# A change to a kernel

A Trainium2 kernel in raw Bass. Each change is traced through the code before it is run; then its result is given, and at the end why.

## The inputs

From the reference program:

~~~python
kernel_name = 'mk_prb_d1_jaxref_r8_34d001'
_drawn_inputs = setup_inputs
def setup_inputs(seed: int=0):
    np.random.seed(seed)
    _w = jnp.asarray
    def _L0_attn_setup():
        import jax, jax.numpy as jnp
        import numpy as np
        B, T, D = (1, 256, 512)
        H, G = (32, 8)
        HD = D // H
        REP = H // G
        KV_DIM = 2 * HD * G
        key = jax.random.key(seed)
        k0, k1, k2, k3 = jax.random.split(key, 4)
        x = jax.random.normal(k0, (B, T, D), dtype=jnp.float32)
        Wq = jax.random.normal(k1, (D, D), dtype=jnp.float32) * 0.02
        Wkv = jax.random.normal(k2, (D, KV_DIM), dtype=jnp.float32) * 0.02
        Wo = jax.random.normal(k3, (D, D), dtype=jnp.float32) * 0.02
        bo = jnp.zeros((D,), dtype=jnp.float32)
        return {'x': x, 'Wq': Wq, 'Wkv': Wkv, 'Wo': Wo, 'bo': bo}
    _L0_attn_in = _L0_attn_setup()
    def _L0_ffn_setup():
        import jax, jax.numpy as jnp
        import numpy as np
        H = 512
        I = 256
        E = 16
        TOPK = 4
        SI = 256
        key = jax.random.key(seed)
        ks = jax.random.split(key, 9)
        s = 0.02
        return {'hidden_states': jax.random.normal(ks[0], (2, 256, H), dtype=jnp.float32), 'gate_w': jax.random.normal(ks[1], (E, H), dtype=jnp.float32) * s, 'bias': jnp.zeros((E,), dtype=jnp.float32), 'Wg': jax.random.normal(ks[2], (E, I, H), dtype=jnp.float32) * s, 'Wu': jax.random.normal(ks[3], (E, I, H), dtype=jnp.float32) * s, 'Wd': jax.random.normal(ks[4], (E, H, I), dtype=jnp.float32) * s, 'Sg': jax.random.normal(ks[5], (SI, H), dtype=jnp.float32) * s, 'Su': jax.random.normal(ks[6], (SI, H), dtype=jnp.float32) * s, 'Sd': jax.random.normal(ks[7], (H, SI), dtype=jnp.float32) * s}
    _L0_ffn_in = _L0_ffn_setup()
    _d = {'L0_attn_x': _L0_attn_in['x'], 'L0_attn_Wq': _L0_attn_in['Wq'], 'L0_attn_Wkv': _L0_attn_in['Wkv'], 'L0_attn_Wo': _L0_attn_in['Wo'], 'L0_attn_bo': _L0_attn_in['bo'], 'L0_ffn_gate_w': _L0_ffn_in['gate_w'], 'L0_ffn_bias': _L0_ffn_in['bias'], 'L0_ffn_Wg': _L0_ffn_in['Wg'], 'L0_ffn_Wu': _L0_ffn_in['Wu'], 'L0_ffn_Wd': _L0_ffn_in['Wd'], 'L0_ffn_Sg': _L0_ffn_in['Sg'], 'L0_ffn_Su': _L0_ffn_in['Su'], 'L0_ffn_Sd': _L0_ffn_in['Sd']}
    _x0 = _d['L0_attn_x']
    _d['L0_attn_x'] = jax.random.normal(jax.random.fold_in(jax.random.key(seed), 1), (4, 256, 512), dtype=_x0.dtype)
    del _x0
    return _d
def setup_inputs(seed=0):
    import zlib
    import numpy as np
    out = dict(_drawn_inputs(seed))
    spreads = {'L0_attn_bo': (0.0, 0.1), 'L0_ffn_bias': (0.0, 0.53)}
    factors = {'L0_attn_Wq': 8.0,
     'L0_ffn_gate_w': 4.329,
     'L0_ffn_Wg': 3.313,
     'L0_ffn_Wu': 3.262,
     'L0_ffn_Wd': 3.241}
    for name, (base, spread) in spreads.items():
        noise = np.random.default_rng([zlib.crc32(name.encode()), seed]).standard_normal(out[name].shape)
        drawn = base * np.exp(spread * noise) if base else spread * noise
        out[name] = jnp.asarray(drawn.astype(out[name].dtype))
    for name, factor in factors.items():
        out[name] = (out[name] * factor).astype(out[name].dtype)
    return out
~~~

## The kernel

This version passes the check below. Parts that the changes do not touch are left out, as marked.

~~~python
from contextlib import ExitStack
import concourse.bass as bass
from concourse import mybir
F32 = mybir.dt.float32
F32R = mybir.dt.float32r
BF16 = mybir.dt.bfloat16
F16 = mybir.dt.float16
I32 = mybir.dt.int32
ALU = mybir.AluOpType
ACT = mybir.ActivationFunctionType
AX = mybir.AxisListType
P = 128
B, T, D = 4, 256, 512
NTOK = B * T
NT = NTOK // P
KD = D // P
H, G = 32, 8
HD = D // H
REP = H // G
QT = T // P
NE, TOPK, FI = 16, 4, 256
FK = FI // P
NSLOT = (TOPK * NTOK + (NE - TOPK) + NE * (P - 1)) // P
BESIDE = ((0, 1), (2,), (3,), (4, 5), (6,), (7, 8), (9,), (10, 11))
SPS = sum(len(s) for s in BESIDE)
assert B * SPS == NSLOT + 1 and SPS % 2 == 0
NCOL = 1 + NSLOT
WCOLS = KD * 2 * FI + FK * D
GUC = KD * 2 * FI
PARTS = (slice(0, GUC), slice(GUC, WCOLS))
HALVES = (slice(0, GUC // 2), slice(GUC // 2, GUC))
STEPS = HALVES + PARTS[1:]
VG = G * HD + NE
TERMS = ((0, 0), (1, 0), (2, 0), (0, 1), (1, 1), (0, 2))
QROWS = len(TERMS) * HD
MROWS = 2
VCOL = 3 * HD + 1
QF = H * HD // P
UNITS = 2 + 2 * B
EARLY = 4
MAXIMA_AT = {2: 0, 3: 1, 4: 2, 5: 3}
SHARED = 1
SCALE = HD ** -0.5
BIG = 1.0e30
EPS = 1e-5
class Steps:
    def __init__(self, eng, sem):
        self.eng, self.sem, self.n = eng, sem, 0
    def did(self, instruction):
        instruction.then_inc(self.sem, 1)
        self.n += 1
    def wait(self):
        self.eng.wait_ge(self.sem, self.n)
def block_program(nc, x, wqk, wvg, wo, bo, ebias, wexp, out):
    xn_rows = nc.dram_tensor("xn_rows", [NTOK + P, D], F32, kind="Internal").ap()
    q_parts = nc.dram_tensor("q_parts", [B, HD, 3, H, T], BF16, kind="Internal").ap()
    k_parts = nc.dram_tensor("k_parts", [HD, 3, G, NTOK], BF16, kind="Internal").ap()
    ctx = ExitStack()
    with ctx:
        def sb(name, shape, dt):
            return ctx.enter_context(nc.sbuf_tensor(name, shape, dt))
        def sem(name):
            return ctx.enter_context(nc.semaphore(name))
# ... lines 64 to 67 left out
        wqk_sb = sb("wqk_sb", [P, KD, (H + G) * HD], F32)
# ... lines 69 to 87 left out
        xgT = sb("xgT", [P, 2, 2, KD, P], F32R)
        th = sb("th", [P, 2, FI], F32)
        zh = sb("zh", [P, FI], F32)
        zz = sb("zz", [P, 2, FI], F32)
        zT = sb("zT", [P, 2, 2, FK, P], F32R)
# ... lines 93 to 105 left out
        negmT = sb("negmT", [MROWS * QT * H // 2, P], BF16)
# ... lines 107 to 123 left out
        where = sb("where", [P, 3, NCOL], I32)
# ... lines 125 to 144 left out
        q_packs = (q_pack[:, :, :], xT[:, :, :].rearrange("p k n -> p (k n)").bitcast(BF16).rearrange("p (h t) -> p h t", h=H))
        k_packs = (k_pack[:, :, :], wqk_sb[:, :, :].rearrange("p k n -> p (k n)")[:, 0:G * T // 2].bitcast(BF16)
                   .rearrange("p (g t) -> p g t", g=G))
        val = vg_sb[:, :, 0:G * HD].rearrange("p t (g d) -> p t g d", g=G)
        val_part = [v_pack[:, :, :, c * HD:(c + 1) * HD] for c in range(3)]
        psum = ctx.enter_context(nc.psum_tensor("psum", [P, 8, 512], F32))
        def bank(i, cols=512):
            return psum[:, i, 0:cols]
        def sems(names):
# ... lines 154 to 164 left out
        w_ready, w_high, w_low = (w_ready_high_low[i:i + 2] for i in (0, 2, 4))
# ... lines 166 to 175 left out
        y_out = [sem(f"y_out{i}") for i in range(2)]
        xn_stored = [sem(f"xn_stored{i}") for i in range(2)]
        parts_out = [sem(f"parts_out{i}") for i in range(2)]
        packed = [sem(f"packed{i}") for i in range(2)]
        packed_next, ones_next = sem("packed_next"), sem("ones_next")
        def arrivals(e):
            return e // 2 + 1 + e % 2
        PACK = 6 * 16
# ... lines 184 to 186 left out
            return 32 + 32 * (u // 2)
        def unit_bank(u):
            return min(u, 3) if u != EARLY else 0
        U1 = NT + 1
        GU, XT, DN, PV = 5, 6, 7, 4
        ZB, NM = 3, PV
        WO = (PV, 3)
        TRB = (0, 1, GU, XT)
        block = ctx.enter_context(nc.Block())
        def pack_half(eng, half, b):
            heads = slice(H // 2 * half, H // 2 * (half + 1))
            groups = slice(G // 2 * half, G // 2 * (half + 1))
            for part, (first, terms) in enumerate(((0, 3), (3, 2), (5, 1))):
                rows = slice(HD * first, HD * (first + terms))
                eng.dma_start(q_pack[rows, heads, :].rearrange("r h t -> r (h t)"),
                              q_parts[b, :, 0:terms, heads, :].rearrange("r c h t -> r c (h t)")).then_inc(packed[half], 16)
                eng.dma_start(k_pack[rows, groups, :].rearrange("r c t -> r (c t)"),
                              k_parts[:, part, 2 * b + half, :].rearrange("r (a n) -> r a n", a=1)
                              .broadcast_to([HD, terms, NTOK])).then_inc(packed[half], 16)
        def pack_one(eng, i, b):
            part, first, terms = ((0, 0, 3), (1, 3, 2), (2, 5, 1))[i // 2]
            rows = slice(HD * first, HD * (first + terms))
            if i % 2 == 0:
                eng.dma_start(q_packs[b % 2][rows].rearrange("r h t -> r (h t)"),
                              q_parts[b, :, 0:terms, :, :].rearrange("r c h t -> r c (h t)")).then_inc(packed_next, 16)
            else:
                eng.dma_start(k_packs[b % 2][rows].rearrange("r c t -> r (c t)"),
                              k_parts[:, part, 2 * b:2 * b + 2, :].rearrange("r (c a) n -> r c (a n)", c=1)
                              .broadcast_to([HD, terms, 2 * NTOK])).then_inc(packed_next, 16)
# ... lines 216 to 294 left out
        def _(pool):
# ... lines 296 to 367 left out
            def rows_of(s):
                return bass.IndirectOffsetOnAxis(ap=tab[:, s + 1, 0:1].bitcast(I32), axis=0)
# ... lines 370 to 378 left out
                for block_ in (first, second):
                    nc.gpsimd.affine_select(out=block_, in_=block_, compare_op=ALU.is_ge, fill=0.0, base=0,
                                            pattern=[[0, REP], [1, P]], channel_multiplier=-1).then_inc(masked, 1)
            def add_rows(b, j):
                s, par = SPS * b + (j - 1), 1 - j % 2
                pool.wait_ge(y_sb, s + 3)
                pool.wait_ge(y_out[1 - par], 8 * SPS * b + 16 * ((j + 1) // 2 + 1))
                if j == 0:
                    pool.wait_ge(att_out, 16 * b + 16)
                nc.gpsimd.indirect_dma_start(out=out, out_offset=rows_of(s), in_=ysb[:, par, :], in_offset=None,
                                             compute_op=ALU.add).then_inc(y_out[par], 16)
            def down_low(place, number):
                pool.wait_ge(w_high[1], number)
                nc.gpsimd.tensor_tensor(wsplit[:, place, 1, PARTS[1]], wraw[:, place, PARTS[1]],
                                        wsplit[:, place, 0, PARTS[1]].bitcast(F32), ALU.subtract).then_inc(w_low[1], 1)
            def first_in(s):
                return pool.value_load(where[0:1, 2, s + 1:s + 2], min_val=0, max_val=NE)
            def down_low_of(number):
                with pool.If(number > 0):
                    down_low(bass.ds((number + 1) % 2, 1), number)
                pool.end_ifs()
            def add_attention(b):
                pool.wait_ge(att_sb, QT * b + (QT + 1))
                pool.wait_ge(y_out[0], 8 * SPS * b + (8 * SPS + 16))
                pool.dma_start(out[T * b:T * (b + 1), :].rearrange("(t p) d -> p t d", p=P), att[:, :, :],
                               accum_op=ALU.add).then_inc(att_out, 16)
            def sequence(b, last):
                for g in range(G):
                    causal(b, g)
                    for j in BESIDE[g]:
                        if not (last and j + 3 >= SPS - 1):
                            gather(SPS * b + (j + 3), 1 - j % 2, SPS * b + (j + 2))
                        s = SPS * b + j
                        if 0 < s < NSLOT:
                            down_low_of(first_in(s))
                        add_rows(b, j)
                add_attention(b)
            pool.wait_ge(proj_ps, UNITS)
            pool.wait_ge(lo_done, UNITS)
            nc.gpsimd.memset(k_packs[1][QROWS:P], 1.0).then_inc(ones_next, 1)
            gather(0, 0, None)
            gather(1, 1, None)
            gather(2, 0, 1)
            pool.wait_ge(ones_next, 1)
            down_low(0, 1)
            pool.wait_ge(att_out, 16)
            for each in stored:
                pool.wait_ge(each, 8 * NT)
# ... lines 427 to 430 left out
        def _(act):
            S = nc.scalar.activation
# ... lines 433 to 460 left out
            def high_part(u):
                act.wait_ge(proj_ps, u + 1)
                if u >= 2:
                    act.wait_ge(parts_out[u % 2], units_out(u - 2))
                S(parts[:, 0, unit_parts(u), :], bank(unit_bank(u)).rearrange("p (f t) -> p f t", f=2),
                  ACT.Copy).then_inc(hi_done, 1)
            def middle_part(u):
                act.wait_ge(rem_done, u + 1)
                S(parts[:, 1, unit_parts(u), :], rest[u % 2].rearrange("p (f t) -> p f t", f=2),
                  ACT.Copy).then_inc(mid_done, 1)
            ws_high_part(2)
            for u in range(EARLY):
                high_part(u)
                middle_part(u)
            def tanh(n, par):
                act.wait_ge(gu_ps, n + 1 - (n >= U1) if isinstance(n, int) else n)
                if not isinstance(n, int) or n >= 2:
                    act.wait_ge(z_done, n - 1)
                S(th[:, par, :], bank(GU, FI), ACT.Tanh, scale=0.5).then_inc(th_done, 1)
            def z_high(n, par, source=ZB):
                act.wait_ge(zt_ps, n + 1)
                S(zT[:, par, 0, :, :], bank(source, FI).rearrange("p (k n) -> p k n", k=FK),
                  ACT.Copy).then_inc(zt_high, 1)
            def x_high(s, par):
                act.wait_ge(xt_ps, s + 1)
                S(xgT[:, par, 0, :, :], bank(XT).rearrange("p (k n) -> p k n", k=KD), ACT.Copy).then_inc(xt_high, 1)
            def weights_high(place, number, cols, part):
                act.wait_ge(w_ready[part], number)
                S(wsplit[:, place, 0, cols], wraw[:, place, cols], ACT.Copy).then_inc(w_high[part], 1)
            def first_in(s):
                return act.value_load(where[0:1, 2, s + 1:s + 2], min_val=0, max_val=NE)
            def gate_up_high(number):
                with act.If(number > 0):
                    place = bass.ds((number + 1) % 2, 1)
                    weights_high(place, number, HALVES[0], 0)
                    weights_high(place, number, HALVES[1], 0)
                act.end_ifs()
            def down_high(number):
                with act.If(number > 0):
                    weights_high(bass.ds((number + 1) % 2, 1), number, PARTS[1], 1)
                act.end_ifs()
            def y_evac(b, j):
                s, par = SPS * b + (j - 1), 1 - j % 2
                act.wait_ge(dn_ps, s + (U1 + 1))
                act.wait_ge(y_out[par], 8 * SPS * b + 16 * (j // 2 + 1))
                S(ysb[:, par, :], bank(DN), ACT.Copy, scale=tab[:, s + 1, 1:2]).then_inc(y_sb, 1)
            def minus_maxima(idx, half):
                act.wait_ge(nmT_ps, idx + 1)
                S(negmT[:, :], psum[0:MROWS * QT * H // 2, NM if idx else 2, 0:P], ACT.Copy).then_inc(nmT_sb, 1)
                act.wait_ge(nmT_sb, idx + 1)
                act.dma_start(q_packs[idx // 2 % 2][QROWS:QROWS + MROWS, H // 2 * half:H // 2 * (half + 1), :]
                              .rearrange("p h (q c) -> p (h q) c", q=QT),
                              negmT[:, :]).then_inc(nm_in, 16)
            def value_part(c):
                if c:
                    act.wait_ge(v_rest, c)
                S(val_part[c], val, ACT.Copy).then_inc(v_high if c < 2 else v_ready, 1)
            for n in range(NT):
                if n:
# ... lines 520 to 543 left out
            def numerators(b, g):
                act.wait_ge(st_ps, G * b + g + 1)
                act.wait_ge(lo16_done, G * b + g + 1)
                S(pexp[:, g % 2, :], psum[:, 0:3, :].rearrange("p a n -> p (a n)"), ACT.Exp,
                  scale=SCALE).then_inc(exp_done, 1)
            def high16(b, g):
                act.wait_ge(masked, 2 * (G * b + g + 1))
                act.wait_ge(pv_ps, G * b + g + 1)
                S(phi[:, g % 2, :], pexp[:, g % 2, :], ACT.Copy).then_inc(hi16_done, 1)
            def context_evac(b):
                for qt in range(QT):
                    act.wait_ge(ct_ps, QT * b + qt + 1)
                    S(ctxT[:, qt, :, :], bank(qt).rearrange("p (k n) -> p k n", k=KD), ACT.Copy).then_inc(ct_sb, 1)
            def sequence(b, last, ahead):
                for g in range(G):
                    numerators(b, g)
                    for j in BESIDE[g]:
                        s, par = SPS * b + j, j % 2
                        here, number = ahead
                        z_high(s + (U1 - 1), 1 - par)
                        if s + 1 < NSLOT:
                            x_high(s + 1, 1 - par)
                            gate_up_high(number)
                        if j == BESIDE[g][-1] and (g == 3 or g == 7 and not last):
                            minus_maxima(2 * b + (g // 4 + 1), 1 - g // 4)
                        if s < NSLOT:
                            tanh(s + U1, par)
                        ahead = number, first_in(s + 2) if s + 2 < NSLOT else None
                        if j == BESIDE[g][0]:
                            high16(b, g)
                        if 0 < s < NSLOT:
                            down_high(here)
                        y_evac(b, j)
                        if 0 < b < B - 1 and j < 6:
                            pack_one(act, j, b + 1)
                context_evac(b)
                return ahead
            ahead = None, first_in(1)
            for b in range(B):
                ahead = sequence(b, b == B - 1, ahead)
        @block.vector
        def _(dve):
            own = Steps(dve, dve_step)
            V = nc.vector
# ... lines 588 to 612 left out
            def xs_low_part(n):
                dve.wait_ge(xs_high, n + 1)
                V.tensor_tensor(xgT[:, n % 2, 1, :, :], xT[:, :, n * P:(n + 1) * P],
                                xgT[:, n % 2, 0, :, :].bitcast(F32), ALU.subtract).then_inc(xs_low, 1)
            def ws_low_part(i):
                dve.wait_ge(ws_high, i + 1)
                V.tensor_tensor(wsplit[:, SHARED, 1, STEPS[i]], wraw[:, 1, STEPS[i]], wsplit[:, SHARED, 0, STEPS[i]].bitcast(F32),
                                ALU.subtract).then_inc(ws_low, 1)
            def remainder(u):
# ... lines 622 to 624 left out
                V.tensor_tensor(rest[u % 2].rearrange("p (f t) -> p f t", f=2),
                                bank(unit_bank(u)).rearrange("p (f t) -> p f t", f=2),
                                parts[:, 0, unit_parts(u), :], ALU.subtract).then_inc(rem_done, 1)
            V.memset(negm[:, :, :, :, :], 0.0).then_inc(ones_set, 1)
            xs_low_part(0)
            xs_low_part(1)
            ws_low_part(0)
            def gated(n, par):
                dve.wait_ge(th_done, n + 1 - (n >= U1) if isinstance(n, int) else n)
                if not isinstance(n, int) or n:
                    dve.wait_ge(z_done, n)
                own.did(V.scalar_tensor_tensor(out=zh[:, :], in0=th[:, par, :], scalar=1.0, in1=bank(GU, FI),
                                               op0=ALU.add, op1=ALU.mult))
                own.wait()
                if not isinstance(n, int) or n >= 2:
                    dve.wait_ge(zt_ps, n - 1)
                V.scalar_tensor_tensor(out=zz[:, par, :], in0=zh[:, :], scalar=0.5, in1=psum[:, GU, FI:2 * FI],
                                       op0=ALU.mult, op1=ALU.mult).then_inc(z_done, 1)
            def over_experts(a):
                return a.rearrange("p (t a) -> p t a", a=1).broadcast_to([P, NT, NE])
# ... lines 645 to 734 left out
            def slot_experts():
# ... lines 736 to 744 left out
                op(V.tensor_tensor(sexp_i[:, 1, 1:NCOL], sexp_i[:, 0, 1:NCOL], sexp_i[:, 0, 0:NCOL - 1], ALU.subtract))
                V.tensor_tensor(where[:, 2, :], where[:, 1, :], sexp_i[:, 1, :], ALU.mult).then_inc(slots_known, 1)
            def shared_out(n):
                dve.wait_ge(dn_ps, n + 1)
                dve.wait_ge(base_in[n % 2], 16 * (n // 2 + 1))
                if n >= 2:
                    dve.wait_ge(stored[n % 2], 16 * (n // 2))
                V.tensor_tensor(ysb[:, n % 2, :], base[:, n % 2, :], bank(DN), ALU.add).then_inc(shared_done, 1)
            def z_low(n, par, source=ZB):
                dve.wait_ge(zt_high, n + 1)
                V.tensor_tensor(zT[:, par, 1, :, :], bank(source, FI).rearrange("p (k n) -> p k n", k=FK),
                                zT[:, par, 0, :, :].bitcast(F32), ALU.subtract).then_inc(zt_sb, 1)
            def maxima(m, g):
                for qt in range(QT):
                    dve.wait_ge(max_ps, QT * m + qt + 1)
                    s_ = (psum[:, 1:3, :] if qt else psum[:, 0:1, :]).rearrange("p a (r n) -> p (a r) n", n=(qt + 1) * P)
                    V.tensor_reduce(negm[:, g // 4, 0, REP * (g % 4):REP * (g % 4) + REP, qt], s_, AX.X, ALU.max,
                                    negate=True).then_inc(negm_done, 1)
                if g % 4 == 3:
                    dve.wait_ge(negm_done, QT * (m + 1))
                    whole, remainder = (negm[:, g // 4, c].rearrange("p h q -> p (h q)") for c in range(MROWS))
                    op(V.tensor_copy(negm_b[:, :], whole))
                    V.tensor_tensor(remainder, whole, negm_b[:, :], ALU.subtract).then_inc(negm_split, 1)
            def x_low(s, par):
                dve.wait_ge(xt_high, s + 1)
                V.tensor_tensor(xgT[:, par, 1, :, :], bank(XT).rearrange("p (k n) -> p k n", k=KD),
                                xgT[:, par, 0, :, :].bitcast(F32), ALU.subtract).then_inc(xt_sb, 1)
# ... lines 772 to 797 left out
            z_low(NT - 1, 1, ZB)
            x_low(0, 0)
            shared_out(NT - 1)
            dve.wait_ge(zt_ps, NT)
            dve.wait_ge(z_done, NT)
            V.memset(zz[:, 1, :], 0.0).then_inc(z_done, 1)
            def first_in(s):
                return dve.value_load(where[0:1, 2, s + 1:s + 2], min_val=0, max_val=NE)
            def gate_up_low(number):
                with dve.If(number > 0):
                    gu_low(bass.ds((number + 1) % 2, 1), number, 0)
                    gu_low(bass.ds((number + 1) % 2, 1), number, 1)
                dve.end_ifs()
            def low16(b, g):
                dve.wait_ge(hi16_done, G * b + g + 1)
                V.tensor_tensor(plo[:, g % 2, :], pexp[:, g % 2, :], phi[:, g % 2, :], ALU.subtract).then_inc(lo16_done, 1)
            def context(b, g):
                i = G * b + g
                dve.wait_ge(pv_ps, i + 3)
                sums = bank(PV, QT * REP * VCOL).rearrange("p (c n) -> p c n", c=QT * REP)
                own.did(V.reciprocal(den[:, :], sums[:, :, VCOL - 1]))
                V.tensor_reduce(csum[:, :, :], sums[:, :, 0:3 * HD].rearrange("p c (j d) -> p c d j", j=3), AX.X,
                                ALU.add).then_inc(csum_done, 1)
                own.wait()
                dve.wait_ge(csum_done, i + 2)
                V.tensor_tensor(ctxs[:, :, g * REP * HD:(g + 1) * REP * HD].rearrange("p a (r d) -> p a r d", r=REP),
                                csum[:, :, :].rearrange("p (a r) d -> p a r d", a=QT),
                                den[:, :].rearrange("p (a r c) -> p a r c", a=QT, c=1).broadcast_to([P, QT, REP, HD]),
                                ALU.mult).then_inc(ctx_done, 1)
                dve.wait_ge(ctx_done, i + 1)
            def attention_out(b):
                for qt in range(QT):
                    dve.wait_ge(wo_ps, QT * b + qt + 1)
                    if qt == 0:
                        dve.wait_ge(att_out, 16 * b + 16)
                    V.tensor_tensor(att[:, qt, :], bank(WO[qt]), bo_sb[:, :], ALU.add).then_inc(att_sb, 1)
            def sequence(b, last, number):
                for g in range(G):
                    for j in BESIDE[g]:
                        s = SPS * b + j
                        z_low(s + (U1 - 1), 1 - j % 2)
                        if s + 1 < NSLOT:
                            x_low(s + 1, 1 - j % 2)
                            gate_up_low(number)
                        if s < NSLOT:
                            gated(s + U1, j % 2)
                        number = first_in(s + 2) if s + 2 < NSLOT else None
                        if j == BESIDE[g][0] and not (last and g >= 4):
                            maxima(G * b + (g + 4), (g + 4) % G)
                        if j == BESIDE[g][0]:
                            if g:
                                context(b, g - 1)
                            low16(b, g)
                    if g == G - 1:
                        context(b, g)
                attention_out(b)
                return number
            dve.wait_ge(slots_known, 1)
            number = first_in(1)
            for b in range(B):
                number = sequence(b, b == B - 1, number)
        @block.tensor
        def _(pe):
            MM, TR = nc.tensor.matmul, nc.tensor.transpose
# ... lines 862 to 913 left out
            def split_weights(place, part, c):
                if isinstance(place, int):
                    return wsplit[:, place, part, c:c + 512]
                return wsplit[:, bass.ds(place, 1), part, c:c + 512].rearrange("p a n -> p (a n)")
            def split_product(dst, lhs, place, first_col, tiles):
                products = [(k, a, w) for k in range(tiles) for a, w in ((0, 0), (0, 1), (1, 0))]
                for m, (k, a, w) in enumerate(products):
                    c = first_col + k * 512
                    last = MM(dst, lhs(a, k), split_weights(place, w, c),
                              start=m == 0, stop=m == len(products) - 1)
                return last
            def gate_up(par, place):
                split_product(bank(GU), lambda a, k: xgT[:, par, a, k, :], place, 0, KD).then_inc(gu_ps, 1)
            def z_transpose(n, par, to=ZB):
                pe.wait_ge(z_done, n + 1)
                for k in range(FK):
                    last = TR(psum[:, to, k * P:(k + 1) * P], zz[:, par, k * P:(k + 1) * P], ident[:, :])
                last.then_inc(zt_ps, 1)
            def down(n, par, place):
                pe.wait_ge(zt_sb, n + 1)
                split_product(bank(DN), lambda a, k: zT[:, par, a, k, :], place, GUC, FK).then_inc(dn_ps, 1)
            def scores_for_max(b, m, g):
                for qt in range(QT):
# ... lines 937 to 947 left out
            def maxima_transpose(steps, half, to=NM):
                pe.wait_ge(negm_split, steps // 4)
                TR(psum[0:MROWS * QT * H // 2, to, 0:P], negm[:, half].rearrange("p c h q -> p (c h q)"),
                   ident[:, :]).then_inc(nmT_ps, 1)
            def rows_transpose(s, par, count):
                pe.wait_ge(xg_in[par], count)
                if not isinstance(s, int) or s:
                    pe.wait_ge(xt_sb, s)
                for k in range(KD):
                    last = TR(psum[:, XT, k * P:(k + 1) * P], xg[:, par, k * P:(k + 1) * P], ident[:, :])
                last.then_inc(xt_ps, 1)
            pe.wait_ge(ws_low, 2)
            for n in range(NT):
# ... lines 961 to 989 left out
                                      start=False, stop=m == NT * TOPK - 1, skip_group_check=True)
                    last.then_inc(table_ps, 1)
                if n == 6:
                    maxima_transpose(4, 0, 2)
                if n:
                    pe.wait_ge(ws_low, 3)
                    if n >= 2:
                        pe.wait_ge(shared_done, n - 1)
                    down(n - 1, (n - 1) % 2, SHARED)
            rows_transpose(0, 0, 16)
            pe.wait_ge(rem_done, UNITS)
            z_transpose(NT - 1, 1, ZB)
            pe.wait_ge(shared_done, NT - 1)
            down(NT - 1, 1, SHARED)
            def scores(b, g, max_steps):
                h0 = REP * g
                pe.wait_ge(exp_done, G * b + g + 1)
                pe.wait_ge(negm_done, 2 * max_steps)
                if g % 4 == 0:
                    pe.wait_ge(nm_in, 16 * (2 * b + g // 4 + 1))
                if g == 0:
                    pe.wait_ge(att_sb, QT * b + 1)
                rows = slice(0, QROWS + MROWS)
                for pr in range(2):
                    MM(psum[:, pr, :], k_packs[b % 2][rows, g, 0:P], q_packs[b % 2][rows, h0 + 2 * pr:h0 + 2 * pr + 2, :],
                       start=True, stop=True)
                MM(psum[:, 2, :], k_packs[b % 2][rows, g, P:T], q_packs[b % 2][rows, h0:h0 + REP, P:T],
                   start=True, stop=True).then_inc(st_ps, 1)
            def weighted(b, g):
                i = G * b + g
                pe.wait_ge(lo16_done, i + 3)
                pe.wait_ge(csum_done, i + 1)
                for qt in range(QT):
                    for r in range(REP):
                        c = (qt * REP + r) * VCOL
                        parts = [(p_, kt) for kt in range(qt + 1) for p_ in (phi, plo)]
                        for m, (p_, kt) in enumerate(parts):
                            col = r * T + qt * P if kt == 0 else 2 * 512 + r * P
                            last = MM(psum[:, PV, c:c + VCOL], p_[:, g % 2, col:col + P],
                                      v_pack[:, QT * (g % B) + kt, 2 * b + g // B, 0:VCOL],
                                      start=m == 0, stop=m == len(parts) - 1, skip_group_check=True)
                last.then_inc(pv_ps, 1)
            def output_projection(b, nm_count):
                pe.wait_ge(ctx_done, G * (b + 1))
                pe.wait_ge(exp_done, G * (b + 1) + 1)
                for qt in range(QT):
                    for k in range(KD):
                        last = TR(psum[:, qt, k * P:(k + 1) * P], ctxs[:, qt, k * P:(k + 1) * P], ident[:, :])
                    last.then_inc(ct_ps, 1)
                pe.wait_ge(nmT_sb, nm_count)
                if b == 0:
                    pe.wait_ge(wo_in, 16)
                for qt in range(QT):
                    pe.wait_ge(ct_sb, QT * b + qt + 1)
                    for k in range(KD):
                        last = MM(bank(WO[qt]), ctxT[:, qt, k, :], wo_sb[:, k, :], start=k == 0, stop=k == KD - 1)
                    last.then_inc(wo_ps, 1)
            pe.wait_ge(slots_known, 1)
            pe.wait_ge(v_ready, 1)
            pe.wait_ge(shared_done, NT)
            def sequence(b, last, before):
                s0 = SPS * b
                def expert_of(s):
                    number = pe.value_load(where[0:1, 1, s + 1:s + 2], min_val=1, max_val=NE)
                    return (number + 1) % 2, number
                prev = expert_of(s0 - 1) if b == 0 else before
                ahead = expert_of(s0)
                for g in range(G):
                    scores(b, g, G * b + (min(g + 4, G) if last else g + 4))
                    for j in BESIDE[g]:
                        s, first = s0 + j, j == BESIDE[g][0]
                        real = not (last and j == SPS - 1)
                        place, number = ahead
                        z_transpose(s + (U1 - 1), 1 - j % 2)
                        if not (last and j + 1 >= SPS - 1):
                            rows_transpose(s + 1, 1 - j % 2, 8 * SPS * b + 16 * ((j + 1) // 2 + 1))
                        if j == BESIDE[g][-1] and (g == 3 or g == 7 and not last):
                            pe.wait_ge(csum_done, G * b + g + 1)
                            maxima_transpose(G * b + (g + 5), 1 - g // 4)
                        if real:
                            pe.wait_ge(w_low[0], 2 * number)
                            pe.wait_ge(xt_sb, s + 1)
                            gate_up(j % 2, place)
                            if j < SPS - (2 if last else 1):
                                ahead = expert_of(s + 1)
                        if first and not (last and g >= 4):
                            pe.wait_ge(exp_done, G * b + g + 2)
                            if b == 0 and g == 0:
                                pe.wait_ge(packed[1], PACK)
                            if g == 4:
                                pe.wait_ge(packed_next, PACK * (b + 1))
                            if b == 0 and g == 4:
                                pe.wait_ge(ones_next, 1)
                            scores_for_max(b, G * b + (g + 4), (g + 4) % G)
                        pe.wait_ge(w_low[1], prev[1])
                        pe.wait_ge(y_sb, s + 1)
                        down(s + (U1 - 1), 1 - j % 2, prev[0])
                        if first:
                            if g:
                                weighted(b, g - 1)
                        elif g == G - 1:
                            if not last:
                                pe.wait_ge(nmT_sb, 2 * b + 3)
                            weighted(b, g)
                        if real:
                            prev = place, number
                output_projection(b, 2 * b + (2 if last else 3))
                return prev
            before = None
            for b in range(B):
                before = sequence(b, b == B - 1, before)
def kernel(**inputs):
    import concourse.bacc as bacc
    import numpy as np
# ... lines 1104 to 1111 left out
    down = np.concatenate([a["L0_ffn_Wd"], a["L0_ffn_Sd"][None]])
# ... lines 1113 to 1126 left out
    args = [nc.dram_tensor(name, v.shape, mybir.dt.from_np(v.dtype), kind="ExternalInput").ap() for name, v in laid.items()]
    out = nc.dram_tensor("out", (NTOK + P, D), F32, kind="ExternalOutput").ap()
# ... lines 1129 to 1132 left out
~~~

## The check

Each version is built for the chip and then run in the instruction-level simulator with its race detector on. The run must end, and the outputs must be finite and agree with the reference within bounds. A version can fail by a data race, a semaphore race, a deadlock, NaN or inf, wrong values, a read of memory that it has not written, or a refusal by the build. The simulator fills memory that was never written with NaN and refuses most reads of bytes that still belong to an earlier tile. The race detector takes semaphore waits and drains, with what follows from them, as order. Queue order serves between TensorE's matmuls and transposes, except in the row-tile case below; on another engine it does not order a compute instruction's write after an earlier compute instruction's read, whatever the distance. It also counts as data races, when nothing orders them, two engines on one PSUM bank and 32-partition quadrant, reads included; two matmuls from different row tiles of one tiling mode into one bank and quadrant; and two Pool instructions in which different Q7 cores both read or both write the same 16 partitions, the cores being counted from each operand's start partition. A wait on an engine's compute instruction covers its earlier compute instructions. Most reads of SBUF or PSUM bytes last written under another tensor's name are refused, padding included.

## Change 1, to the kernel above

~~~diff
--- before.py
+++ after.py
@@ -145,6 +145,8 @@
         q_packs = (q_pack[:, :, :], xT[:, :, :].rearrange("p k n -> p (k n)").bitcast(BF16).rearrange("p (h t) -> p h t", h=H))
         k_packs = (k_pack[:, :, :], wqk_sb[:, :, :].rearrange("p k n -> p (k n)")[:, 0:G * T // 2].bitcast(BF16)
                    .rearrange("p (g t) -> p g t", g=G))
+        zf = (wqk_sb[:, :, :].rearrange("p k n -> p (k n)")[:, G * T // 2:G * T // 2 + 2 * FI]
+              .rearrange("p (a k n) -> p a k n", a=2, k=FK))
         val = vg_sb[:, :, 0:G * HD].rearrange("p t (g d) -> p t g d", g=G)
         val_part = [v_pack[:, :, :, c * HD:(c + 1) * HD] for c in range(3)]
         psum = ctx.enter_context(nc.psum_tensor("psum", [P, 8, 512], F32))
@@ -177,7 +179,7 @@
         xn_stored = [sem(f"xn_stored{i}") for i in range(2)]
         parts_out = [sem(f"parts_out{i}") for i in range(2)]
         packed = [sem(f"packed{i}") for i in range(2)]
-        packed_next, ones_next = sem("packed_next"), sem("ones_next")
+        packed_next, ones_next, z_out = sem("packed_next"), sem("ones_next"), sem("z_out")
         def arrivals(e):
             return e // 2 + 1 + e % 2
         PACK = 6 * 16
@@ -187,10 +189,10 @@
             return 32 + 32 * (u // 2)
         def unit_bank(u):
             return min(u, 3) if u != EARLY else 0
-        U1 = NT + 1
         GU, XT, DN, PV = 5, 6, 7, 4
-        ZB, NM = 3, PV
-        WO = (PV, 3)
+        GUB = (GU, 3)
+        ZB, NM = 3, 2
+        WO = (PV, 2)
         TRB = (0, 1, GU, XT)
         block = ctx.enter_context(nc.Block())
         def pack_half(eng, half, b):
@@ -379,12 +381,12 @@
                 for block_ in (first, second):
                     nc.gpsimd.affine_select(out=block_, in_=block_, compare_op=ALU.is_ge, fill=0.0, base=0,
                                             pattern=[[0, REP], [1, P]], channel_multiplier=-1).then_inc(masked, 1)
-            def add_rows(b, j):
-                s, par = SPS * b + (j - 1), 1 - j % 2
-                pool.wait_ge(y_sb, s + 3)
-                pool.wait_ge(y_out[1 - par], 8 * SPS * b + 16 * ((j + 1) // 2 + 1))
-                if j == 0:
-                    pool.wait_ge(att_out, 16 * b + 16)
+            def add_rows(s):
+                par = s % 2
+                pool.wait_ge(y_sb, s + 2)
+                pool.wait_ge(y_out[1 - par], 16 + (16 * ((s - 1) // 2 + 1) if s else 0))
+                if s % SPS == SPS - 2:
+                    pool.wait_ge(att_out, 16 * (s // SPS + 1) + 16)
                 nc.gpsimd.indirect_dma_start(out=out, out_offset=rows_of(s), in_=ysb[:, par, :], in_offset=None,
                                              compute_op=ALU.add).then_inc(y_out[par], 16)
             def down_low(place, number):
@@ -399,7 +401,8 @@
                 pool.end_ifs()
             def add_attention(b):
                 pool.wait_ge(att_sb, QT * b + (QT + 1))
-                pool.wait_ge(y_out[0], 8 * SPS * b + (8 * SPS + 16))
+                newest = min(SPS * b + (SPS - 3), NSLOT - 1) if b < B - 1 else NSLOT - 1
+                pool.wait_ge(y_out[newest % 2], 16 + 16 * (newest // 2 + 1))
                 pool.dma_start(out[T * b:T * (b + 1), :].rearrange("(t p) d -> p t d", p=P), att[:, :, :],
                                accum_op=ALU.add).then_inc(att_out, 16)
             def sequence(b, last):
@@ -411,7 +414,10 @@
                         s = SPS * b + j
                         if 0 < s < NSLOT:
                             down_low_of(first_in(s))
-                        add_rows(b, j)
+                        if s >= 2:
+                            add_rows(s - 2)
+                if last:
+                    add_rows(NSLOT - 1)
                 add_attention(b)
             pool.wait_ge(proj_ps, UNITS)
             pool.wait_ge(lo_done, UNITS)
@@ -473,14 +479,22 @@
                 high_part(u)
                 middle_part(u)
             def tanh(n, par):
-                act.wait_ge(gu_ps, n + 1 - (n >= U1) if isinstance(n, int) else n)
-                if not isinstance(n, int) or n >= 2:
+                act.wait_ge(gu_ps, n + 1)
+                if n >= 2:
                     act.wait_ge(z_done, n - 1)
-                S(th[:, par, :], bank(GU, FI), ACT.Tanh, scale=0.5).then_inc(th_done, 1)
+                S(th[:, par, :], bank(GUB[par] if n >= NT else GU, FI), ACT.Tanh, scale=0.5).then_inc(th_done, 1)
             def z_high(n, par, source=ZB):
                 act.wait_ge(zt_ps, n + 1)
                 S(zT[:, par, 0, :, :], bank(source, FI).rearrange("p (k n) -> p k n", k=FK),
                   ACT.Copy).then_inc(zt_high, 1)
+            def z_rows(s):
+                par = s % 2
+                act.wait_ge(zt_ps, NT + s + 1)
+                if s >= 2:
+                    act.wait_ge(zt_sb, NT + s - 1)
+                S(zf[:, par, :, :], bank(DN, FI).rearrange("p (k n) -> p k n", k=FK), ACT.Copy).then_inc(z_out, 1)
+                act.wait_ge(z_out, s + 1)
+                S(zT[:, par, 0, :, :], zf[:, par, :, :], ACT.Copy).then_inc(zt_high, 1)
             def x_high(s, par):
                 act.wait_ge(xt_ps, s + 1)
                 S(xgT[:, par, 0, :, :], bank(XT).rearrange("p (k n) -> p k n", k=KD), ACT.Copy).then_inc(xt_high, 1)
@@ -499,14 +513,14 @@
                 with act.If(number > 0):
                     weights_high(bass.ds((number + 1) % 2, 1), number, PARTS[1], 1)
                 act.end_ifs()
-            def y_evac(b, j):
-                s, par = SPS * b + (j - 1), 1 - j % 2
-                act.wait_ge(dn_ps, s + (U1 + 1))
-                act.wait_ge(y_out[par], 8 * SPS * b + 16 * (j // 2 + 1))
+            def y_evac(s):
+                par = s % 2
+                act.wait_ge(dn_ps, NT + s + 1)
+                act.wait_ge(y_out[par], 16 + 16 * (s // 2))
                 S(ysb[:, par, :], bank(DN), ACT.Copy, scale=tab[:, s + 1, 1:2]).then_inc(y_sb, 1)
             def minus_maxima(idx, half):
                 act.wait_ge(nmT_ps, idx + 1)
-                S(negmT[:, :], psum[0:MROWS * QT * H // 2, NM if idx else 2, 0:P], ACT.Copy).then_inc(nmT_sb, 1)
+                S(negmT[:, :], psum[0:MROWS * QT * H // 2, NM, 0:P], ACT.Copy).then_inc(nmT_sb, 1)
                 act.wait_ge(nmT_sb, idx + 1)
                 act.dma_start(q_packs[idx // 2 % 2][QROWS:QROWS + MROWS, H // 2 * half:H // 2 * (half + 1), :]
                               .rearrange("p h (q c) -> p (h q) c", q=QT),
@@ -556,26 +570,32 @@
                     S(ctxT[:, qt, :, :], bank(qt).rearrange("p (k n) -> p k n", k=KD), ACT.Copy).then_inc(ct_sb, 1)
             def sequence(b, last, ahead):
                 for g in range(G):
-                    numerators(b, g)
                     for j in BESIDE[g]:
                         s, par = SPS * b + j, j % 2
                         here, number = ahead
-                        z_high(s + (U1 - 1), 1 - par)
+                        if j == BESIDE[g][0]:
+                            numerators(b, g)
                         if s + 1 < NSLOT:
                             x_high(s + 1, 1 - par)
-                            gate_up_high(number)
+                        if s:
+                            z_rows(s - 1)
                         if j == BESIDE[g][-1] and (g == 3 or g == 7 and not last):
                             minus_maxima(2 * b + (g // 4 + 1), 1 - g // 4)
+                        if s + 1 < NSLOT:
+                            gate_up_high(number)
                         if s < NSLOT:
-                            tanh(s + U1, par)
+                            tanh(NT + s, par)
                         ahead = number, first_in(s + 2) if s + 2 < NSLOT else None
                         if j == BESIDE[g][0]:
                             high16(b, g)
+                        if s >= 2:
+                            y_evac(s - 2)
                         if 0 < s < NSLOT:
                             down_high(here)
-                        y_evac(b, j)
                         if 0 < b < B - 1 and j < 6:
                             pack_one(act, j, b + 1)
+                if last:
+                    y_evac(NSLOT - 1)
                 context_evac(b)
                 return ahead
             ahead = None, first_in(1)
@@ -630,15 +650,16 @@
             xs_low_part(1)
             ws_low_part(0)
             def gated(n, par):
-                dve.wait_ge(th_done, n + 1 - (n >= U1) if isinstance(n, int) else n)
-                if not isinstance(n, int) or n:
+                source = GUB[par] if n >= NT else GU
+                dve.wait_ge(th_done, n + 1)
+                if n:
                     dve.wait_ge(z_done, n)
-                own.did(V.scalar_tensor_tensor(out=zh[:, :], in0=th[:, par, :], scalar=1.0, in1=bank(GU, FI),
+                own.did(V.scalar_tensor_tensor(out=zh[:, :], in0=th[:, par, :], scalar=1.0, in1=bank(source, FI),
                                                op0=ALU.add, op1=ALU.mult))
                 own.wait()
-                if not isinstance(n, int) or n >= 2:
+                if n >= 2:
                     dve.wait_ge(zt_ps, n - 1)
-                V.scalar_tensor_tensor(out=zz[:, par, :], in0=zh[:, :], scalar=0.5, in1=psum[:, GU, FI:2 * FI],
+                V.scalar_tensor_tensor(out=zz[:, par, :], in0=zh[:, :], scalar=0.5, in1=psum[:, source, FI:2 * FI],
                                        op0=ALU.mult, op1=ALU.mult).then_inc(z_done, 1)
             def over_experts(a):
                 return a.rearrange("p (t a) -> p t a", a=1).broadcast_to([P, NT, NE])
@@ -754,6 +775,11 @@
                 dve.wait_ge(zt_high, n + 1)
                 V.tensor_tensor(zT[:, par, 1, :, :], bank(source, FI).rearrange("p (k n) -> p k n", k=FK),
                                 zT[:, par, 0, :, :].bitcast(F32), ALU.subtract).then_inc(zt_sb, 1)
+            def z_rest(s):
+                par = s % 2
+                dve.wait_ge(zt_high, NT + s + 1)
+                V.tensor_tensor(zT[:, par, 1, :, :], zf[:, par, :, :], zT[:, par, 0, :, :].bitcast(F32),
+                                ALU.subtract).then_inc(zt_sb, 1)
             def maxima(m, g):
                 for qt in range(QT):
                     dve.wait_ge(max_ps, QT * m + qt + 1)
@@ -798,9 +824,6 @@
             z_low(NT - 1, 1, ZB)
             x_low(0, 0)
             shared_out(NT - 1)
-            dve.wait_ge(zt_ps, NT)
-            dve.wait_ge(z_done, NT)
-            V.memset(zz[:, 1, :], 0.0).then_inc(z_done, 1)
             def first_in(s):
                 return dve.value_load(where[0:1, 2, s + 1:s + 2], min_val=0, max_val=NE)
             def gate_up_low(number):
@@ -834,22 +857,25 @@
             def sequence(b, last, number):
                 for g in range(G):
                     for j in BESIDE[g]:
-                        s = SPS * b + j
-                        z_low(s + (U1 - 1), 1 - j % 2)
+                        s, first = SPS * b + j, j == BESIDE[g][0]
                         if s + 1 < NSLOT:
                             x_low(s + 1, 1 - j % 2)
+                        if not first and g:
+                            context(b, g - 1)
+                        if first and not (last and g >= 4):
+                            maxima(G * b + (g + 4), (g + 4) % G)
+                        if s:
+                            z_rest(s - 1)
+                        if s + 1 < NSLOT:
                             gate_up_low(number)
                         if s < NSLOT:
-                            gated(s + U1, j % 2)
+                            gated(NT + s, j % 2)
                         number = first_in(s + 2) if s + 2 < NSLOT else None
-                        if j == BESIDE[g][0] and not (last and g >= 4):
-                            maxima(G * b + (g + 4), (g + 4) % G)
-                        if j == BESIDE[g][0]:
-                            if g:
+                        if first:
+                            low16(b, g)
+                            if g and len(BESIDE[g]) == 1:
                                 context(b, g - 1)
-                            low16(b, g)
-                    if g == G - 1:
-                        context(b, g)
+                context(b, G - 1)
                 attention_out(b)
                 return number
             dve.wait_ge(slots_known, 1)
@@ -924,6 +950,13 @@
                 return last
             def gate_up(par, place):
                 split_product(bank(GU), lambda a, k: xgT[:, par, a, k, :], place, 0, KD).then_inc(gu_ps, 1)
+            def gate_up_half(par, place, half):
+                for k in range(KD // 2 * half, KD // 2 * (half + 1)):
+                    for a, w in ((0, 0), (0, 1), (1, 0)):
+                        last = MM(bank(GUB[par]), xgT[:, par, a, k, :], split_weights(place, w, k * 512),
+                                  start=k == 0 and a == w == 0, stop=k == KD - 1 and a == 1, skip_group_check=True)
+                if half:
+                    last.then_inc(gu_ps, 1)
             def z_transpose(n, par, to=ZB):
                 pe.wait_ge(z_done, n + 1)
                 for k in range(FK):
@@ -990,12 +1023,17 @@
                                       start=False, stop=m == NT * TOPK - 1, skip_group_check=True)
                     last.then_inc(table_ps, 1)
                 if n == 6:
-                    maxima_transpose(4, 0, 2)
+                    maxima_transpose(4, 0)
                 if n:
                     pe.wait_ge(ws_low, 3)
                     if n >= 2:
                         pe.wait_ge(shared_done, n - 1)
                     down(n - 1, (n - 1) % 2, SHARED)
+            pe.wait_ge(slots_known, 1)
+            def expert_of(s):
+                number = pe.value_load(where[0:1, 1, s + 1:s + 2], min_val=1, max_val=NE)
+                return (number + 1) % 2, number
+            expert = {0: expert_of(0)}
             rows_transpose(0, 0, 16)
             pe.wait_ge(rem_done, UNITS)
             z_transpose(NT - 1, 1, ZB)
@@ -1044,34 +1082,22 @@
                     for k in range(KD):
                         last = MM(bank(WO[qt]), ctxT[:, qt, k, :], wo_sb[:, k, :], start=k == 0, stop=k == KD - 1)
                     last.then_inc(wo_ps, 1)
-            pe.wait_ge(slots_known, 1)
             pe.wait_ge(v_ready, 1)
             pe.wait_ge(shared_done, NT)
-            def sequence(b, last, before):
+            def sequence(b, last, expert):
                 s0 = SPS * b
-                def expert_of(s):
-                    number = pe.value_load(where[0:1, 1, s + 1:s + 2], min_val=1, max_val=NE)
-                    return (number + 1) % 2, number
-                prev = expert_of(s0 - 1) if b == 0 else before
-                ahead = expert_of(s0)
                 for g in range(G):
-                    scores(b, g, G * b + (min(g + 4, G) if last else g + 4))
                     for j in BESIDE[g]:
-                        s, first = s0 + j, j == BESIDE[g][0]
-                        real = not (last and j == SPS - 1)
-                        place, number = ahead
-                        z_transpose(s + (U1 - 1), 1 - j % 2)
-                        if not (last and j + 1 >= SPS - 1):
-                            rows_transpose(s + 1, 1 - j % 2, 8 * SPS * b + 16 * ((j + 1) // 2 + 1))
-                        if j == BESIDE[g][-1] and (g == 3 or g == 7 and not last):
-                            pe.wait_ge(csum_done, G * b + g + 1)
-                            maxima_transpose(G * b + (g + 5), 1 - g // 4)
-                        if real:
+                        s, first, par = s0 + j, j == BESIDE[g][0], j % 2
+                        if first:
+                            scores(b, g, G * b + (min(g + 4, G) if last else g + 4))
+                        if s + 1 < NSLOT:
+                            rows_transpose(s + 1, 1 - par, 8 * SPS * b + 16 * ((j + 1) // 2 + 1))
+                        if s < NSLOT:
+                            place, number = expert[s]
                             pe.wait_ge(w_low[0], 2 * number)
                             pe.wait_ge(xt_sb, s + 1)
-                            gate_up(j % 2, place)
-                            if j < SPS - (2 if last else 1):
-                                ahead = expert_of(s + 1)
+                            gate_up_half(par, place, 0)
                         if first and not (last and g >= 4):
                             pe.wait_ge(exp_done, G * b + g + 2)
                             if b == 0 and g == 0:
@@ -1081,23 +1107,33 @@
                             if b == 0 and g == 4:
                                 pe.wait_ge(ones_next, 1)
                             scores_for_max(b, G * b + (g + 4), (g + 4) % G)
-                        pe.wait_ge(w_low[1], prev[1])
-                        pe.wait_ge(y_sb, s + 1)
-                        down(s + (U1 - 1), 1 - j % 2, prev[0])
+                        if j == BESIDE[g][-1] and (g == 3 or g == 7 and not last):
+                            maxima_transpose(G * b + (g + 5), 1 - g // 4)
+                        if s:
+                            pe.wait_ge(y_sb, s - 1)
+                            z_transpose(NT + s - 1, 1 - par, DN)
+                        if s < NSLOT:
+                            gate_up_half(par, place, 1)
+                        if s + 1 < NSLOT:
+                            expert[s + 1] = expert_of(s + 1)
+                        if s >= 2:
+                            place, number = expert.pop(s - 2)
+                            pe.wait_ge(w_low[1], number)
+                            pe.wait_ge(z_out, s)
+                            down(NT + s - 2, par, place)
                         if first:
                             if g:
                                 weighted(b, g - 1)
                         elif g == G - 1:
-                            if not last:
-                                pe.wait_ge(nmT_sb, 2 * b + 3)
                             weighted(b, g)
-                        if real:
-                            prev = place, number
+                if last:
+                    place, number = expert.pop(NSLOT - 1)
+                    pe.wait_ge(w_low[1], number)
+                    pe.wait_ge(y_sb, NSLOT)
+                    down(NT + NSLOT - 1, (NSLOT - 1) % 2, place)
                 output_projection(b, 2 * b + (2 if last else 3))
-                return prev
-            before = None
             for b in range(B):
-                before = sequence(b, b == B - 1, before)
+                sequence(b, b == B - 1, expert)
 def kernel(**inputs):
     import concourse.bacc as bacc
     import numpy as np
~~~

### Trace

1. The hunks, in order.
 - `zf`: view of `wqk_sb` floats 1024:1536. New semaphore `z_out`.
 - `U1` goes. `GUB=(5,3)`, `NM=2`, `WO=(4,2)`.
 - Pool: `add_rows(s)` has new counts on `y_sb`, `y_out`, `att_out`. `add_attention` waits for `newest`. Slots are added two steps late, with a tail `add_rows(NSLOT - 1)`.
 - ACT: `tanh` reads `GUB[par]`; `z_rows` goes DN to `zf` to `zT`; `y_evac(s)` runs two steps late; the order changes.
 - DVE: `gated` source, `z_rest`; the memset of `zz` is removed; contexts are moved.
 - PE: `gate_up_half`, transposes of z into DN, `expert` dictionary, `down(s-2)`, tail down. The `csum_done` and `nmT_sb` waits that guarded PV are removed.

2. Constants. NSLOT = 6140 // 128 = 47, SPS = 12, 4*12 = 48. Slots are 0..46; step 47 has none. Old counts give the starting values. Old `add_rows` at step k waited `y_sb` k+2 while the k-th `y_evac` was increment k+1, so one `y_sb` increment comes earlier. Both `y_out` semaphores start at 16 likewise. For `att_out`, DVE at block b waits 16b+16 before overwriting `att`; this means block b-1's add only if the start is 16.

3. Is `zf` legal and free? `wqk_sb` holds 4*640 = 2560 floats per partition; `k_packs[1]` takes 0:1024, `zf` 1024:1536. It keeps the same tensor name, and ACT writes it before any read. Its previous readers, the projections, precede `z_transpose` on PE, and `z_rows(0)` waits `zt_ps` 9. Reuse: `z_rows(s)` waits `zt_sb` NT+s-1, which is `z_rest(s-2)`. The ACT read of `zf` follows `act.wait_ge(z_out, s + 1)`. Closed.

4. Is DN safe with two uses? Step s: `z_transpose(s-1)` waits `y_sb` s-1, equal to 1+(s-2), the evacuation of slot s-3. `down(s-2)` waits `z_out` s, the read by `z_rows(s-1)`. At step 1, `shared_done` NT covers the last shared read. At step 2, `y_sb` 1 is already met, so does anything order the transpose after `z_rows(0)`? It waits `z_done` 10, from `gated(9)` in DVE step 1, which follows `z_rest(0)` and its `zt_high` 9 wait; ACT issued that copy after `z_out` 1. Ordered. Step 47: the transpose of slot 46 waits `y_sb` 46, evacuation of slot 44; `down(45)` waits `z_out` 47; the tail down waits `y_sb` 47, evacuation of 45. Closed.

5. `zT` parity: `z_rows(s-1)` overwrites what `down(s-3)` read; ACT's `y_evac(s-3)` at step s-1 waited `dn_ps` NT+s-2. Closed.

6. Gate/up banks. Step 0 uses bank 5, freed by `z_done` 8. Step 1 uses bank 3, whose z was read before `zt_sb` 8. A middle step s: `xt_sb` s+1 comes from DVE step s-1, after `gated(s-2)`; that covers the tanh read through `th_done`. The start flag is only on the first product, and between the halves PE writes banks 0..2 and 7. By the Trainium skill's PSUM page a first matmul clears only its own bank and quadrants, so the partial sum stays. `xgT[1-par]` is rewritten after `xt_ps` s+2, behind half 1 of slot s-1. Closed.

7. Bank 2 as NM. At b=0, j=5, the transpose waits `negm_split` 2, after the maxima of m=7 read banks 0..2; `scores_for_max` had waited the exp. The next `scores` (g=4) waits `nm_in` 32, behind the evacuation. At g=7 it is evacuated before `nmT_sb` 3, which precedes WO's bank 2. `attention_out` reads bank 2 before `att_sb` 3, which `scores(1,0)` waits for. PV is no longer written by a maxima transpose, so the two removed waits guarded nothing left. `scores_for_max` has hidden lines; its banks are inferred from the reader in `maxima`.

8. Weights. `down_high` for number n at step s overwrites the place of n-2, last used at slot s-2 at the latest. It now follows `y_evac(s-2)`, which waits for that down. At step 1, place 1 is SHARED, read before `zt_ps` 9. `gate_up_high` at step s follows `z_rows(s-1)`, hence half 1 of slot s-1. The refill rules in `load` are not visible.

9. Contexts. Single-slot groups call `context(b,g-1)` after `low16`; double ones at the second slot. `weighted(7)` at j=11 needs `csum_done` of context 6, which DVE issues at j=11 before `z_rest`. No cycle. `th` and `zz` are guarded by `z_done` n-1 and `zt_ps` n-1, and the removed memset's increment is matched by NT+s counts everywhere printed.

10. Pool counts. `add_rows(0)` waits `y_sb` 2 and `y_out[1]` 16. `add_rows(1)` waits `y_sb` 3 and `y_out[0]` 32. `y_evac(2)` waits `y_out[0]` 32, from `add_rows(0)` at pool step 2. All reachable.

11. The `att_out` wait: `if s % SPS == SPS - 2: pool.wait_ge(att_out, 16 * (s // SPS + 1) + 16)`. Is each met?
 - s=10, called at step 12 (b=1, j=0): needs 32; `add_attention(0)` was issued after step 11: 16+16 = 32. Met.
 - s=22: needs 48, after `add_attention(1)`. Met.
 - s=34: needs 64, after `add_attention(2)`. Met.
 - Last block: step 47 calls `add_rows(45)`, 45 % 12 = 9, no wait. Then `if last: add_rows(NSLOT - 1)` calls s=46: 46 % 12 = 10, 46 // 12 = 3, needs 16*4+16 = 80.

12. Who supplies 80? At that point there are 16 at the start plus three adds = 64. The fourth add is `add_attention(3)`, the pool statement directly after this call. Pool stands in its own wait and cannot issue it. Could the start be 32? Then DVE's wait of 32 at b=1 could be satisfied before `add_attention(0)` read `att` and would not stand for that add, which it appears to be there for; step 2 therefore likely stands at 16. `add_attention(3)` itself needs `y_out[0]` at 16+16*24 = 400, including slot 46's add, so that order is fixed too.

13. Weighing: the pool's final wait for 80 with only 64 reachable is independent of data and schedule. Other engines' printed waits all resolve, and no earlier race or illegal operand was found. The forecast is that the run proceeds to the last slot and then hangs with slot 46's rows and block 3's attention never added.

Verdict before the run: it deadlocks (chance of passing: 3 in 100).

### Result

The version deadlocked.

~~~text
DeadlockException: Deadlock detected!
simulate(): machine quiescent with 5 timeline(s) still parked — deadlock:
  Core 0: PL waits for an instruction of its own.
  The program has branches, so an instruction said to be still to come may never run.
  Core 0: PL is stuck at I-2799 (RegisterMove, just before kernel.py:390): att_out (Sem170) is 64 and must be >= 80. PL I-2803 (DMACopy, kernel.py:406) would add 16, but comes 3 instructions after this wait, on the same engine.
  Core 0: SP is stuck at I-18823 (EventSemaphore): barrier_Pool_Activation_PE_DVE_SP_release (Sem97) is 0 and must be >= 1. PL I-18826 (EventSemaphore) would add 4, but comes 7 instructions after I-2799, where PL is stuck.
  Core 0: PE is stuck at I-18819 (EventSemaphore, just after kernel.py:1083): barrier_Pool_Activation_PE_DVE_SP_release (Sem97) is 0 and must be >= 1. PL I-18826 (EventSemaphore) would add 4, but comes 7 instructions after I-2799, where PL is stuck.
  Core 0: ACT is stuck at I-18817 (EventSemaphore, just after kernel.py:570): barrier_Pool_Activation_PE_DVE_SP_release (Sem97) is 0 and must be >= 1. PL I-18826 (EventSemaphore) would add 4, but comes 7 instructions after I-2799, where PL is stuck.
  Core 0: DVE is stuck at I-18821 (EventSemaphore, just after kernel.py:856): barrier_Pool_Activation_PE_DVE_SP_release (Sem97) is 0 and must be >= 1. PL I-18826 (EventSemaphore) would add 4, but comes 7 instructions after I-2799, where PL is stuck.
~~~

## Trying a fix

Steps 11 and 12 found this fault: Pool parks in `add_rows(NSLOT - 1)` with `att_out` at 64 against 80, and the DMACopy of `add_attention(3)`, 3 instructions later, would add 16. The four barrier waits follow. Slot 46 must be excluded from this wait.

~~~diff
--- before.py
+++ after.py
@@ -386,5 +386,5 @@
                 pool.wait_ge(y_sb, s + 2)
                 pool.wait_ge(y_out[1 - par], 16 + (16 * ((s - 1) // 2 + 1) if s else 0))
-                if s % SPS == SPS - 2:
+                if s % SPS == SPS - 2 and s < NSLOT - 1:
                     pool.wait_ge(att_out, 16 * (s // SPS + 1) + 16)
                 nc.gpsimd.indirect_dma_start(out=out, out_offset=rows_of(s), in_=ysb[:, par, :], in_offset=None,
~~~

Slots 10, 22 and 34 keep their waits for 32, 48 and 64, so each block's attention add stays ordered before later row adds. Slot 46 still waits for slot 45's add through `y_out[1]` at 384, and `add_attention(3)` waits for `y_out[0]` at 400. The other engines had reached the final barrier. A value error or a race reported late could still show, but the printed counts give none. Chance of passing: 88 in 100.

The patched version passed the check.

The pass confirms that `add_rows(46)` no longer blocks `add_attention(3)`, and that no second fault lay behind it in the simulator; the patched version was not run on a chip. The patch cures the fault and adds no order. It gives up nothing of the change: `att_out` 64 was already awaited at slot 34, and the `y_out` waits order slot 46's add. No other printed place needs mending.

## Why change 1 failed

The rule comes from the code and the message: an engine stopped at a wait issues nothing behind it until the wait is met, so a wait that needs an increment from behind itself on its own engine never ends. Before the change the wait stood under `if j == 0`, once per block and behind the previous block's `add_attention`; its largest count was 64. A chip would hang too (not run); the Trainium skill's page on debugging hangs names unsatisfiable semaphore waits as a cause.

The trace in hindsight. The forecast was right, and so was its cause. Steps 11 and 12 decided it, and they hold: they evaluate the wait at each slot that meets the condition. Step 12's inference that `att_out` starts at 16, drawn from the DVE wait since the first increment is not printed, agrees with the message's 64. Step 7 inferred the banks of `scores_for_max` from its reader, and step 8 left the refill rules in `load` open; the pass of the patched version shows no fault there, in the simulator only. The trace named no second fault, and none showed.

To carry over. When a pipeline is delayed by some steps and drained by a tail call, evaluate each wait whose condition or count depends on the index at the drained index, and check that no increment it needs stands behind that wait on the same engine or depends on it through another engine.
